# A change to a kernel

A Trainium2 kernel in raw Bass. Each change is traced through the code before it is run; then its result is given, and at the end why.

## The inputs

From the reference program:

~~~python
kernel_name = 'mk_flamingo_gated_d4_seqx_r8_a0c88b'
~~~

The reference program's inputs, by name, type and shape:

~~~text
x: float32 [8, 256, 128]
ctx_1024: float32 [8, 256, 128]
g_xattn: float32 [4]
g_ffn: float32 [4]
L0_xattn_random_features: float32 [8, 32]
L0_ffn_W_qkv: float32 [128, 384]
L0_ffn_b_qkv: float32 [384]
L0_ffn_W_gate: float32 [128, 8]
L0_ffn_b_gate: float32 [8]
L0_ffn_W_experts: float32 [8, 128, 128]
L0_ffn_b_experts: float32 [8, 128]
L1_xattn_Wq: float32 [128, 512]
L1_xattn_Wkv: float32 [128, 1024]
L1_xattn_Wout: float32 [512, 128]
L1_xattn_bout: float32 [128]
L1_ffn_w_router: float32 [128, 8]
L1_ffn_fc1_w: float32 [8, 128, 256]
L1_ffn_fc2_w: float32 [8, 128, 128]
L1_ffn_gate_w: float32 [128, 256]
L1_ffn_up_w: float32 [128, 256]
L1_ffn_down_w: float32 [256, 128]
L2_xattn_Wq: float32 [128, 128]
L2_xattn_bq: float32 [128]
L2_xattn_Wk: float32 [128, 128]
L2_xattn_bk: float32 [128]
L2_xattn_Wv: float32 [128, 128]
L2_xattn_bv: float32 [128]
L2_xattn_Wo: float32 [128, 128]
L2_xattn_bo: float32 [128]
L2_ffn_shared_w1: float32 [128, 512]
L2_ffn_shared_b1: float32 [512]
L2_ffn_shared_w2: float32 [512, 128]
L2_ffn_shared_b2: float32 [128]
L2_ffn_router_w: float32 [128, 8]
L2_ffn_router_b: float32 [8]
L2_ffn_exp_w1: float32 [8, 128, 512]
L2_ffn_exp_b1: float32 [8, 512]
L2_ffn_exp_w2: float32 [8, 512, 128]
L2_ffn_exp_b2: float32 [8, 128]
L3_xattn_Wq: float32 [128, 128]
L3_xattn_bq: float32 [128]
L3_xattn_Wk: float32 [128, 128]
L3_xattn_bk: float32 [128]
L3_xattn_Wv: float32 [128, 128]
L3_xattn_bv: float32 [128]
L3_xattn_Wo: float32 [128, 128]
L3_xattn_bo: float32 [128]
L3_ffn_sim_matrix: float32 [128, 16]
L3_ffn_gates: float32 [16]
L3_ffn_q_proj: float32 [16, 128, 128]
L3_ffn_k_proj: float32 [16, 128, 128]
L3_ffn_v_proj: float32 [16, 128, 128]
L3_ffn_o_proj: float32 [16, 128, 128]
~~~

## The kernel

This version passes the check below. Parts that the changes do not touch are left out, as marked.

~~~python
from contextlib import ExitStack
import numpy as np
import concourse.bass as bass
from concourse import mybir
F32, BF16 = mybir.dt.float32, mybir.dt.bfloat16
ACT = mybir.ActivationFunctionType
ALU = mybir.AluOpType
AX = mybir.AxisListType
NB, T, D = 8, 256, 128
P = 128
NT = T // P
H, HD = 16, 8
# ... lines 13 to 21 left out
RF_SCALE = float(D) ** -0.25
# ... lines 23 to 61 left out
        self.sem, self.n = sem, 0
# ... lines 63 to 88 left out
    def sem(self, name):
        if name not in self.sems:
            s = self.ctx.enter_context(self.nc.semaphore(name))
            self.first = s.num if self.first is None else min(self.first, s.num)
            self.last = s.num if self.last is None else max(self.last, s.num)
            self.sems[name] = s
        return self.sems[name]
# ... lines 96 to 107 left out
    def at(self, s, lag, r):
        u, rest = divmod(s - self.first - r, self.rounds)
        return u - lag if s >= self.first and rest == 0 and 0 <= u - lag < self.count else -1
    def close(self, s):
        return s - self.closing_from if s >= self.closing_from else -1
class TopSelect(Units):
# ... lines 114 to 173 left out
    def copy_pT(self, act, u):
# ... lines 175 to 177 left out
        self.k.nc.scalar.activation(self.pT[:, u % 2, :, :], self.banks[2][:, :], ACT.Copy).then_inc(self.pT_copied, 1)
class LayerNorm:
    def __init__(self, k, side, tag, x, bank):
        self.k, self.x, self.bank = k, x, bank
# ... lines 182 to 198 left out
    def pool(self, pool):
        pool.wait_ge(self.var_ready, 1)
        self.k.nc.gpsimd.tensor_tensor(self.rstd[:, :], self.var[:, :], self.k.half[:, 0:NT],
# ... lines 202 to 206 left out
    def act(self, act):
        act.wait_ge(self.turned, NT)
        self.k.nc.scalar.activation(self.yT[:, :], self.bank[:, 0:T], ACT.Copy).then_inc(self.yT_ready, 1)
class Performer(Units):
# ... lines 211 to 213 left out
        self.k, self.x, self.ctxT, self.ctx_tok, self.banks, self.load = k, x, ctxT, ctx_tok, banks, load
# ... lines 215 to 277 left out
    def act(self, act, s):
        nc, b = self.k.nc, self.banks
        if s == 1:
            self.ln.act(act)
            for half in range(2):
                act.wait_ge(self.proj_ready, 2 * half + 2)
                nc.scalar.activation(self.kf[:, 2 * half:2 * half + 2, :], b[2 + half][:, :], ACT.Exp, bias=self.k.kbias[:, 0:1],
                                     scale=RF_SCALE).then_inc(self.exp_ready, 1)
        if s == 2:
            for half in range(2):
                act.wait_ge(self.proj_ready, NG + 2 * half + 2)
                nc.scalar.activation(self.qf[:, 2 * half:2 * half + 2, :], b[half][:, :], ACT.Exp,
                                     scale=RF_SCALE).then_inc(self.exp_ready, 1)
        u = self.at(s, 1, 0)
        if u >= 0:
# ... lines 293 to 295 left out
            nc.scalar.activation(self.a[u % 4], b[u % 2][:, 0:3 * P], ACT.Copy).then_inc(self.a_copied, 1)
        u = self.at(s, 3, 0)
        if u >= 0 and u % HG == HG - 1:
            g = u // HG
            act.wait_ge(self.pv_done, 2 * g + 2)
            nc.scalar.activation(self.oT[:, g, :], b[2][:, (g % 2) * T:(g % 2 + 1) * T], ACT.Copy).then_inc(self.oT_copied, 1)
# ... lines 302 to 307 left out
    def pool(self, pool, s):
# ... lines 309 to 315 left out
        if s == 2:
            for half in range(2):
                pool.wait_ge(self.exp_ready, half + 1)
                v = self.kf[:, 2 * half:2 * half + 2, :]
# ... lines 320 to 352 left out
class HeadAttention(TopSelect):
# ... lines 354 to 356 left out
        self.k, self.x, self.banks, self.topk, self.layer, self.gate = k, x, banks, topk, layer, gate
# ... lines 358 to 437 left out
    def copy_pT(self, act, u):
# ... lines 439 to 441 left out
        self.k.nc.scalar.activation(self.pT[u % 4], self.banks[2][:, :].rearrange("p (k t) -> p k t", k=NT),
                                    ACT.Copy).then_inc(self.pT_copied, 1)
# ... lines 444 to 469 left out
    def act(self, act, s):
# ... lines 471 to 473 left out
        for what in self.projected(s):
            act.wait_ge(self.proj, self.order.index(what) + 1)
            if what == "v":
                e = nc.scalar.activation(self.v[:, :, :, 0:HD], b[3][:, 0:NT * D].rearrange("p (j h d) -> p j h d", j=NT, d=HD),
                                         ACT.Copy)
            elif what == "k":
                e = nc.scalar.activation(self.kT, b[2][:, 0:T], ACT.Identity, bias=self.k.w[f"bk{L}"])
            else:
                e = nc.scalar.activation(self.qT, b[0][:, 0:T], ACT.Identity, bias=self.k.bq_scaled[f"bq{L}"][:, :], scale=HD ** -0.5)
# ... lines 483 to 493 left out
        if u >= 0 and u % HG == HG - 1:
            g = u // HG
            act.wait_ge(self.pv_done, 2 * g + 2)
            nc.scalar.activation(self.oT[:, g, :], b[3][:, (g % 2) * T:(g % 2 + 1) * T], ACT.Copy).then_inc(self.oT_copied, 1)
        if self.close(s) == 3:
            act.wait_ge(self.o_turned, 1)
            nc.scalar.activation(self.otT[:, :], b[2][:, 0:T], ACT.Copy).then_inc(self.otT_ready, 1)
# ... lines 501 to 539 left out
class PlainHeads(Units):
    RING = 4
    def __init__(self, k, side, layer, x, ctxT, banks, tag, gate=None, router=None, before=None):
        self.name = f"heads{layer}"
        self.k, self.x, self.banks, self.layer, self.gate = k, x, banks, layer, gate
        self.before = before
# ... lines 546 to 668 left out
    def act(self, act, s):
# ... lines 670 to 672 left out
        for what in self.projected(s):
            act.wait_ge(self.proj, self.order.index(what) + 1)
            if what == "v":
                e = nc.scalar.activation(self.v[:, :, :, 0:HD], b[1][:, 0:NT * D].rearrange("p (j h d) -> p j h d", j=NT, d=HD),
                                         ACT.Copy)
            elif what == "k":
                e = nc.scalar.activation(self.kT, b[2][:, 0:T], ACT.Identity, bias=self.k.w[f"bk{L}"])
            else:
                e = nc.scalar.activation(self.qT, b[3][:, 0:T], ACT.Identity, bias=self.k.bq_scaled[f"bq{L}"][:, :], scale=HD ** -0.5)
# ... lines 682 to 696 left out
        if u >= 0:
# ... lines 698 to 700 left out
            nc.scalar.activation(self.pT[u % 4], b[2][:, :].rearrange("p (k t) -> p k t", k=NT), ACT.Copy).then_inc(self.pT_copied, 1)
        u = self.at(s, 3, 0)
        if u >= 0 and u % HG == HG - 1:
            g = u // HG
            act.wait_ge(self.pv_done, 2 * g + 2)
            nc.scalar.activation(self.oT[:, g, :], b[3][:, (g % 2) * T:(g % 2 + 1) * T], ACT.Copy).then_inc(self.oT_copied, 1)
        if self.close(s) == 3:
            act.wait_ge(self.o_turned, 1)
            nc.scalar.activation(self.otT[:, :], b[2][:, 0:T], ACT.Copy).then_inc(self.otT_ready, 1)
# ... lines 710 to 747 left out
class WideAttention(TopSelect):
# ... lines 749 to 751 left out
        self.k, self.x, self.ctxT, self.banks, self.gate = k, x, ctxT, banks, gate
# ... lines 753 to 830 left out
    def act(self, act, s):
        nc, b = self.k.nc, self.banks
        if s == 0:
            for half in range(2):
                act.wait_ge(self.proj, 2 * half + 2)
                nc.scalar.activation(self.kT[:, 2 * half:2 * half + 2, :], b[2 + half][:, :], ACT.Copy).then_inc(self.proj_copied, 1)
        if s == 1:
            self.ln.act(act)
            for j in range(NT):
                act.wait_ge(self.proj, 4 + j + 1)
                nc.scalar.activation(self.v[:, j, :, 0:HD1], b[2 + j][:, :].rearrange("p (h d) -> p h d", d=HD1),
                                     ACT.Copy).then_inc(self.proj_copied, 1)
        if s == 2:
            for half in range(2):
                act.wait_ge(self.proj, 6 + 2 * half + 2)
                nc.scalar.activation(self.qT[:, 2 * half:2 * half + 2, :], b[2 * half][:, :], ACT.Copy,
                                     scale=HD1 ** -0.5).then_inc(self.proj_copied, 1)
# ... lines 848 to 857 left out
        if u >= 0:
            act.wait_ge(self.rden_ready, u + 1)
            for j in range(NT):
                e = nc.scalar.activation(self.o[:, j, u * HD1:(u + 1) * HD1], b[3][:, j * (HD1 + 1):j * (HD1 + 1) + HD1],
                                         ACT.Copy, scale=self.rden[:, u, j:j + 1])
            e.then_inc(self.o_ready, 1)
        if self.close(s) == 0:
            for j in range(NT):
                act.wait_ge(self.back, j + 1)
                nc.scalar.activation(self.otT[:, j, :, :], b[2 * j][:, :], ACT.Copy).then_inc(self.otT_ready, 1)
# ... lines 868 to 895 left out
class Router:
    def __init__(self, k, side, tag, kind, lhsT, weight, bias, bank, t_bank):
        self.k, self.kind, self.lhsT, self.weight, self.bias, self.bank, self.t_bank = k, kind, lhsT, weight, bias, bank, t_bank
# ... lines 899 to 926 left out
    def act_turn(self, act):
        act.wait_ge(self.turned, 1)
        self.k.nc.scalar.activation(self.combT[:, :], self.t_bank[:, 0:T], ACT.Copy).then_inc(self.combT_ready, 1)
# ... lines 930 to 967 left out
class LinearExperts(Units):
    PART = 4
    def __init__(self, k, side, x, out, att, banks, gate, before):
        self.name = "linear"
        self.k, self.x, self.out, self.att, self.banks, self.gate, self.before = k, x, out, att, banks, gate, before
# ... lines 973 to 976 left out
        self.y_ps, self.bias_ps, self.acc_ready = k.sem(n + "y_ps"), k.sem(n + "bias_ps"), k.sem(n + "acc")
        self.parts = E8 // self.PART
        self.units(2, NT * self.parts, 1, 0, 1)
    def products(self, pe, u):
        j, part = divmod(u, self.parts)
        self.k.nc.tensor.matmul(self.banks[2 + part][:, :], self.yT[:, j * P:(j + 1) * P],
                                self.k.w["exp0"][:, part * 512:(part + 1) * 512], start=True, stop=True).then_inc(self.y_ps, 1)
    def pe(self, pe, s):
        nc, w, b = self.k.nc, self.k.w, self.banks
        if s == 0:
            self.att.pe_back(pe)
            for u in range(self.parts):
                self.products(pe, u)
        if s == 2:
            pe.wait_ge(self.att.o_ready, NT)
            for j in range(NT):
                mm = nc.tensor.matmul(b[0][:, j * D:(j + 1) * D], self.rt.combT[:, j * P:(j + 1) * P], w["bias0"],
                                      start=True, stop=True)
            mm.then_inc(self.bias_ps, 1)
        u = self.at(s, 1, 0) + self.parts
        if self.parts <= u < self.count:
            pe.wait_ge(self.acc_ready, self.PART * (u - self.parts + 1))
            self.products(pe, u)
    def act(self, act, s):
        pass
    def pool(self, pool, s):
        pass
    def dve(self, dve, s):
        nc = self.k.nc
        if s == 1:
            self.att.dve_normalise(dve)
        u = self.at(s, 0, 0)
        if u >= 0:
            j, part = divmod(u, self.parts)
            if u == 0:
                dve.wait_ge(self.att.o_ready, NT)
            dve.wait_ge(self.y_ps, u + 1)
            for i in range(self.PART):
                e = self.PART * part + i
                if u > 0 or i > 0:
                    dve.wait_ge(self.acc_ready, self.PART * u + i)
                first = self.att.o if e == 0 else self.acc
                nc.vector.scalar_tensor_tensor(out=self.acc[:, j, :], in0=self.banks[2 + part][:, i * D:(i + 1) * D],
                                               scalar=self.rt.comb[:, j, e:e + 1], in1=first[:, j, :], op0=ALU.mult,
                                               op1=ALU.add).then_inc(self.acc_ready, 1)
        if self.close(s) == 0:
            dve.wait_ge(self.acc_ready, E8 * NT)
            dve.wait_ge(self.bias_ps, 1)
            self.chain.link(dve, nc.vector.tensor_tensor(
                self.acc[:, :, :], self.acc[:, :, :], self.banks[0][:, 0:NT * D].rearrange("p (j d) -> p j d", j=NT), ALU.add))
            if self.before is not None:
                dve.wait_ge(self.before.stored, 16)
            self.chain.link(dve, nc.vector.scalar_tensor_tensor(out=self.out[:, :, :], in0=self.acc[:, :, :],
                                                                scalar=self.k.tg[:, self.gate:self.gate + 1], in1=self.x[:, :, :],
                                                                op0=ALU.mult, op1=ALU.add))
class WeightedSum:
    def __init__(self, k, side, tag, comb):
        self.k, self.comb = k, comb
        self.acc, self.part = k.sb(f"moe_acc{side}", [P, NT, D]), k.sb(f"moe_part{side}", [P, 2, NT, D])
        n = f"sum{side}{tag}_"
        self.taken, self.added = k.sem(n + "taken"), k.sem(n + "added")
    def act_first(self, y):
        self.k.nc.scalar.activation(self.acc[:, :, :], y, ACT.Copy).then_inc(self.taken, 1)
    def act_expert(self, act, e, y):
        if e >= 2:
            act.wait_ge(self.added, e - 1)
        for j in range(NT):
            ins = self.k.nc.scalar.activation(self.part[:, e % 2, j, :], y[:, j * D:(j + 1) * D], ACT.Copy,
                                              scale=self.comb[:, j, e:e + 1])
        ins.then_inc(self.taken, 1)
    def pool_expert(self, pool, e):
        pool.wait_ge(self.taken, e + 2)
        if e >= 1:
            pool.wait_ge(self.added, e)
        self.k.nc.gpsimd.tensor_tensor(self.acc[:, :, :], self.acc[:, :, :], self.part[:, e % 2, :, :],
                                       ALU.add).then_inc(self.added, 1)
class GatedExperts(Units):
    def __init__(self, k, side, x, banks, gate):
        self.name = "gated"
        self.k, self.x, self.banks, self.gate = k, x, banks, gate
        self.ln = LayerNorm(k, side, "a", x, banks[0])
        self.rt = Router(k, side, "a", "top", self.ln.yT, "router1", None, banks[2], banks[3])
        buf = Workspace(k, side)
        self.th, self.hT = buf.p[:, 0, :, :], buf.p[:, 1, :, :]
        self.sum = WeightedSum(k, side, "a", self.rt.comb)
# ... lines 1062 to 1068 stand in the diff
        pe.wait_ge(self.hT_ready, self.N)
        pe.wait_ge(self.sum.taken, E8 + 1)
    def pe(self, pe, s):
        nc, w, b = self.k.nc, self.k.w, self.banks
        if s == 1:
            self.ln.pe(pe)
        if s == 2:
            pe.wait_ge(self.ln.yT_ready, 1)
            self.rt.pe_logits(pe)
        u = self.at(s, 0, 0)
        if u >= 0:
            if u >= 2:
                pe.wait_ge(self.hT_ready, u - 1)
            if u < 2:
                pw, gw = w["gate_w"][:, u * D:(u + 1) * D], w["up_w"][:, u * D:(u + 1) * D]
            else:
                pw, gw = (w["fc1"][:, (2 * (u - 2) + i) * D:(2 * (u - 2) + i + 1) * D] for i in range(2))
            nc.tensor.matmul(b[u % 2][:, 0:T], pw, self.ln.yT[:, :], start=True, stop=True)
            nc.tensor.matmul(b[u % 2][:, T:2 * T], gw, self.ln.yT[:, :], start=True, stop=True).then_inc(self.h_ps, 1)
        if s == 5:
            self.rt.pe_turn(pe)
        u = self.at(s, 2, 0)
        if u == 1:
            pe.wait_ge(self.rt.combT_ready, 1)
            pe.wait_ge(self.hT_ready, 2)
            for j in range(NT):
                for c in range(2):
                    mm = nc.tensor.matmul(b[2][:, j * D:(j + 1) * D], self.hT[:, c, j * P:(j + 1) * P],
                                          w["down_w"][:, c * D:(c + 1) * D], start=(c == 0), stop=(c == 1))
            mm.then_inc(self.y_ps, 1)
        if u >= 2:
            pe.wait_ge(self.hT_ready, u + 1)
            if u >= 3:
                pe.wait_ge(self.sum.taken, u - 2)
            for j in range(NT):
                mm = nc.tensor.matmul(b[3 - u % 2][:, j * D:(j + 1) * D], self.hT[:, u % 2, j * P:(j + 1) * P],
                                      w["fc2"][:, (u - 2) * D:(u - 1) * D], start=True, stop=True)
            mm.then_inc(self.y_ps, 1)
    def act(self, act, s):
        nc = self.k.nc
        if s == 1:
            self.ln.act(act)
        if s == 3:
            self.rt.act_exp(act)
        if s == 5:
            self.rt.act_turn(act)
        u = self.at(s, 0, 0)
        if u >= 0:
            act.wait_ge(self.h_ps, u + 1)
# ... lines 1118 to 1123 stand in the diff
            self.sum.act_first(self.banks[2][:, 0:NT * D])
        if u >= 2:
            act.wait_ge(self.y_ps, u)
            self.sum.act_expert(act, u - 2, self.banks[3 - u % 2])
# ... lines 1128 to 1133 stand in the diff
    def dve(self, dve, s):
        nc, b = self.k.nc, self.banks
        if s == 0:
            self.ln.dve_stats(dve)
        if s == 1:
            self.ln.dve_scale(dve)
        if s == 3:
            self.rt.dve_max(dve)
        if s == 4:
            self.rt.dve_choose(dve)
        u = self.at(s, 1, 0)
        if u >= 0:
            dve.wait_ge(self.th_ready, u + 1)
# ... lines 1147 to 1157 stand in the diff
                                                                scalar=self.k.tg[:, self.gate:self.gate + 1], in1=self.x[:, :, :],
                                                                op0=ALU.mult, op1=ALU.add))
class GeluExperts(Units):
    def __init__(self, k, side, x, banks, gate, weights):
        self.name = "gelu"
        self.weights = weights
        self.k, self.x, self.banks, self.gate = k, x, banks, gate
        self.ln = LayerNorm(k, side, "c", x, banks[0])
        self.rt = Router(k, side, "b", "renorm", self.ln.yT, "router2", "br2", banks[2], banks[3])
        buf = Workspace(k, side)
        self.hT = [buf.kT, buf.qT]
        self.sum = WeightedSum(k, side, "b", self.rt.comb)
        n = f"gelu{side}_"
        self.chain = Chain(k.sem(n + "dve"))
        self.h_ps, self.hT_ready, self.y_ps = k.sem(n + "h_ps"), k.sem(n + "hT"), k.sem(n + "y_ps")
        self.N = 1 + E8
        self.units(3, self.N, 2, 4, 1)
    def pe(self, pe, s):
        nc, w, b = self.k.nc, self.k.w, self.banks
        if s == 1:
            self.ln.pe(pe)
        if s == 2:
            pe.wait_ge(self.ln.yT_ready, 1)
            self.rt.pe_logits(pe)
        u = self.at(s, 0, 0)
        if u >= 0:
            if u == 0 and self.weights is not None:
                pe.wait_ge(self.weights, 16)
            for c in range(FF2):
                if u >= 1 and c % 2 == 0:
                    pe.wait_ge(self.hT_ready, FF2 * (u - 1) + c + 2)
                mm = nc.tensor.matmul(b[c // 2][:, (c % 2) * T:(c % 2 + 1) * T], w["w1"][:, (u * FF2 + c) * 128:(u * FF2 + c + 1) * 128],
                                      self.ln.yT[:, :], start=True, stop=True)
                if c % 2 == 1:
                    mm.then_inc(self.h_ps, 1)
        if s == 5:
            self.rt.pe_turn(pe)
        u = self.at(s, 1, 1)
        if u >= 0:
            if u == 0:
                pe.wait_ge(self.rt.combT_ready, 1)
            if u >= 2:
                pe.wait_ge(self.sum.taken, u - 1)
            pe.wait_ge(self.hT_ready, FF2 * (u + 1))
            for j in range(NT):
                out = b[2 + u % 2][:, j * D:(j + 1) * D]
                if u == 0:
                    nc.tensor.matmul(out, self.rt.combT[:, j * P:(j + 1) * P], w["bias2"], start=True, stop=False)
                for c in range(FF2):
                    mm = nc.tensor.matmul(out, self.hT[u % 2][:, c, j * P:(j + 1) * P],
                                          w["w2"][:, (u * FF2 + c) * 128:(u * FF2 + c + 1) * 128],
                                          start=(u > 0 and c == 0), stop=(c == FF2 - 1))
            mm.then_inc(self.y_ps, 1)
    def act(self, act, s):
        nc = self.k.nc
        if s == 1:
            self.ln.act(act)
        if s == 3:
            self.rt.act_exp(act)
        if s == 5:
            self.rt.act_turn(act)
        u = self.at(s, 0, 0)
        if u >= 0:
            for c in range(FF2):
                act.wait_ge(self.h_ps, 2 * u + c // 2 + 1)
                if u >= 2 and c == 0:
                    act.wait_ge(self.y_ps, u - 1)
                nc.scalar.activation(self.hT[u % 2][:, c, :], self.banks[c // 2][:, (c % 2) * T:(c % 2 + 1) * T], ACT.Gelu,
                                     bias=self.k.w["b1"][:, u * FF2 + c:u * FF2 + c + 1]).then_inc(self.hT_ready, 1)
        u = self.at(s, 2, 0)
        if u == 0:
            act.wait_ge(self.y_ps, 1)
            self.sum.act_first(self.banks[2][:, 0:NT * D])
        if u >= 1:
            act.wait_ge(self.y_ps, u + 1)
            self.sum.act_expert(act, u - 1, self.banks[2 + u % 2])
    def pool(self, pool, s):
        if s == 0:
            self.ln.pool(pool)
        u = self.at(s, 2, 1)
# ... lines 1238 to 1254 left out
class MixedAttention(Units):
# ... lines 1256 to 1258 left out
        self.k, self.x, self.batch, self.bank, self.gate, self.weights = k, x, batch, bank, gate, weights
# ... lines 1260 to 1363 left out
    def act(self, act, s):
# ... lines 1365 to 1376 left out
        if s == 5:
            act.wait_ge(self.turned, 1)
            nc.scalar.activation(self.wT[:, :], b[:, 0:T], ACT.Copy).then_inc(self.wT_ready, 1)
        i = self.at(s, 0, 0)
        if i >= 0:
            act.wait_ge(self.wb_ps, i + 1)
            nc.scalar.activation(self.wb[:, 2 * i:2 * i + 2, :], b[:, :], ACT.Copy).then_inc(self.wb_ready, 1)
        if self.after_z(s) == self.PAIRS - 1:
            act.wait_ge(self.qkv_ps, 1)
            nc.scalar.activation(self.qT, b[:, 0:T], ACT.Copy, scale=D ** -0.5).then_inc(self.qkv_copied, 1)
            nc.scalar.activation(self.kT, b[:, T:2 * T], ACT.Copy).then_inc(self.qkv_copied, 1)
        c = self.close(s)
        if c == 0:
            act.wait_ge(self.qkv_ps, 2)
            nc.scalar.activation(self.v[:, :, :], b[:, 0:NT * D], ACT.Copy).then_inc(self.qkv_copied, 1)
# ... lines 1392 to 1396 left out
        if c == 4:
            act.wait_ge(self.pT_ps, 1)
            nc.scalar.activation(self.pT, b[:, :].rearrange("p (k t) -> p k t", k=NT), ACT.Copy).then_inc(self.pT_copied, 1)
        if c == 5:
            act.wait_ge(self.o_ps, 1)
            nc.scalar.activation(self.oT, b[:, 0:T], ACT.Copy).then_inc(self.o_copied, 1)
# ... lines 1403 to 1405 left out
    def pool(self, pool, s):
# ... lines 1407 to 1409 left out
        if s == 2:
            pool.wait_ge(self.rn_in, 1)
            nc.gpsimd.tensor_tensor(self.rn[:, :], self.ssq[:, :], self.k.half[:, 0:NT], ALU.pow).then_inc(self.rn_ready, 1)
# ... lines 1413 to 1546 left out
    assert order is None or [order.count(letter) for letter in "QPM"] == [len(lane) for lane in lanes + [[]]][0:3]
# ... lines 1548 to 1576 left out
def flamingo(nc, dram):
    with ExitStack() as ctx:
# ... lines 1579 to 1595 left out
        at = 0
# ... lines 1597 to 1608 left out
        k.half, k.tg, k.kbias = k.sb("minus_half", [P, E16]), k.sb("tanh_g", [P, 8]), k.sb("k_stab", [P, 1])
# ... lines 1610 to 1615 left out
        th = k.sb("setup_tanh", [P, E16])
# ... lines 1617 to 1628 left out
        with nc.Block() as block:
# ... lines 1630 to 1638 left out
            def _(pool):
                nc.gpsimd.memset(k.half[:, :], -0.5).then_inc(preset, 1)
# ... lines 1641 to 1651 left out
                nc.gpsimd.tensor_tensor(simn[:, :], simsq[:, :], k.half[:, :], ALU.pow).then_inc(simn_ready, 1)
            @block.vector
            def _(dve):
# ... lines 1655 to 1670 left out
                v.tensor_scalar(k.sig[:, :], th[:, :], 0.5, 0.5, ALU.mult, ALU.add)
# ... lines 1672 to 1686 left out
            def _(act):
                act.wait_ge(weights_in["const"], 16)
                nc.scalar.activation(k.ident16[:, :], k.w["ident"], ACT.Copy)
                nc.scalar.activation(k.part_rows16[:, :], k.w["part_rows"], ACT.Copy)
# ... lines 1691 to 1693 left out
                nc.scalar.activation(th[:, :], k.psum[3][:, 0:E16], ACT.Tanh, scale=0.5).then_inc(gates_th, 1)
# ... lines 1695 to 1778 left out
~~~

## The check

Each version is built for the chip and then run in the instruction-level simulator with its race detector on. The run must end, and the outputs must be finite and agree with the reference within bounds. A version can fail by a data race, a semaphore race, a deadlock, NaN or inf, wrong values, a read of memory that it has not written, or a refusal by the build. The simulator fills memory that was never written with NaN and refuses most reads of bytes that still belong to an earlier tile.

## Change 1, to the kernel above

~~~diff
--- before.py
+++ after.py
@@ -1062,7 +1062,7 @@
         n = f"moe{side}_"
         self.chain = Chain(k.sem(n + "dve"))
         self.h_ps, self.th_ready, self.u_ready = k.sem(n + "h_ps"), k.sem(n + "th"), k.sem(n + "u")
-        self.hT_ready, self.y_ps = k.sem(n + "hT"), k.sem(n + "y_ps")
+        self.hT_ready, self.y_ps, self.half_ready = k.sem(n + "hT"), k.sem(n + "y_ps"), k.sem(n + "half")
         self.N = 2 + E8
         self.units(3, self.N, 1, 3, 1)
     def wait_banks(self, pe):
@@ -1118,6 +1118,9 @@
             if u >= 2:
                 act.wait_ge(self.hT_ready, u - 1)
             nc.scalar.activation(self.th[:, u % 2, :], self.banks[u % 2][:, 0:T], ACT.Tanh, scale=0.5).then_inc(self.th_ready, 1)
+            if u >= 2:
+                act.wait_ge(self.y_ps, u - 2 if u > 3 else 1)
+            nc.scalar.activation(self.hT[:, u % 2, :], self.banks[u % 2][:, T:2 * T], ACT.Copy, scale=0.5).then_inc(self.half_ready, 1)
         u = self.at(s, 2, 0)
         if u == 1:
             act.wait_ge(self.y_ps, 1)
@@ -1128,6 +1131,12 @@
     def pool(self, pool, s):
         if s == 0:
             self.ln.pool(pool)
+        u = self.at(s, 1, 0)
+        if u >= 0:
+            pool.wait_ge(self.half_ready, u + 1)
+            pool.wait_ge(self.u_ready, u + 1)
+            hT = self.hT[:, u % 2, :]
+            self.k.nc.gpsimd.tensor_tensor(hT, hT, self.th[:, u % 2, :], ALU.mult).then_inc(self.hT_ready, 1)
         u = self.at(s, 3, 0)
         if u >= 2:
             self.sum.pool_expert(pool, u - 2)
@@ -1147,11 +1156,6 @@
             th = self.th[:, u % 2, :]
             nc.vector.scalar_tensor_tensor(out=th, in0=th, scalar=1.0, in1=b[u % 2][:, 0:T], op0=ALU.add,
                                            op1=ALU.mult).then_inc(self.u_ready, 1)
-            dve.wait_ge(self.u_ready, u + 1)
-            if u >= 2:
-                dve.wait_ge(self.y_ps, u - 2 if u > 3 else 1)
-            nc.vector.scalar_tensor_tensor(out=self.hT[:, u % 2, :], in0=th, scalar=0.5, in1=b[u % 2][:, T:2 * T],
-                                           op0=ALU.mult, op1=ALU.mult).then_inc(self.hT_ready, 1)
         if self.close(s) == 0:
             dve.wait_ge(self.sum.added, E8)
             self.chain.link(dve, nc.vector.scalar_tensor_tensor(out=self.x[:, :, :], in0=self.sum.acc[:, :, :],
~~~

### Trace

1. The hunks, all in `GatedExperts`.
- Hunk 1 adds the semaphore `half_ready`.
- Hunk 2 adds on ScalarE, in the unit `at(s, 0, 0)`, a wait on `y_ps` and a Copy with scale 0.5 from `banks[u % 2][:, T:2 * T]` into `hT[:, u % 2, :]`, incrementing `half_ready`.
- Hunk 3 adds on GpSimd, in the unit `at(s, 1, 0)`, waits on `half_ready` and `u_ready` and the product `hT = hT * th`, incrementing `hT_ready`.
- Hunk 4 removes from VectorE the waits on `u_ready` and `y_ps` and the product that wrote `hT` and incremented `hT_ready`.

2. Constants. `exp0` is cut in parts of 512 columns with `PART = 4`, and the name `E8` gives 8 experts, so `N = 10` and u runs 0 to 9. The body of `units(3, self.N, 1, 3, 1)` is left out; `GeluExperts` passes 2 in the third place and uses r = 1, so the third argument reads as `rounds`, here 1. Then `at(s, lag, 0)` is `s - first - lag`; call `t = s - first`.

3. Arithmetic and operands. Before: `th = (tanh(g/2) + 1) * g`, then `hT = th * 0.5 * up`. After: `hT = 0.5 * up`, then `hT = hT * th`. The product is the same, with at most one more rounding in the dtype of `hT`, whose declaration is left out. GpSimd touches only `hT` and `th`; `th` is written by ScalarE and both come from `buf.p` of `Workspace`, and `hT` is a matmul stationary operand, which must lie in SBUF. ScalarE reads PSUM and writes SBUF. Both are legal. `hT[:, u % 2, :]` is written by the Copy before GpSimd's read, closed by `pool.wait_ge(self.half_ready, u + 1)`.

4. Counts of `y_ps`. PE increments it once for down unit 1 (value 1) and once for each down unit v ≥ 2 (value v). Down unit v is issued at t = v + 2. Slot `hT[:, u % 2]` was last read by down unit u − 2 (or unit 1 for u = 2, 3).
- u = 2, 3: wait 1, exact.
- u = 4: last reader is down unit 2, value 2, wait 2.
- u = 9: last reader is unit 7, wait 7.
The overwrite of `hT` is ordered after PE's read.

5. Can the new ScalarE wait on `y_ps` block for ever? It now stands at t = u, one step earlier than on VectorE. ScalarE at t = 2 waits for `y_ps` ≥ 1, which PE gives at t = 3. PE's stream at t = 3 first runs h unit 3, waiting `hT_ready` ≥ 2. That needs GpSimd unit 1 (t = 2), which needs `half_ready` ≥ 2 (ScalarE t = 1) and `u_ready` ≥ 2 (VectorE t = 2, needing `th_ready` ≥ 2, ScalarE t = 1). All lie before the blocked point. Down unit 1 then waits on `combT_ready`, given by `act_turn` at s == 5 at the top of `act`. That depends on `first`.

6. The value of `first`. `LinearExperts` passes 2 first, and VectorE's normalise is at s == 1 with units after it; `GeluExperts` passes 3. In `GatedExperts` the logits are at s == 2, and h units need `yT` from s == 1. The first argument 3 reads as `first = 3`. Then t = 2 is s = 5, and `if s == 5: self.rt.act_turn(act)` is issued ahead of the unit u = 2 in the same step. `act_turn` waits `turned`, from `pe_turn` at PE s == 5, behind h unit 2, which waits `hT_ready` ≥ 1 (GpSimd t = 1). No cycle: `combT_ready` comes before the blocking wait.

7. Later trips. ScalarE t = 4 waits `y_ps` ≥ 2, down unit 2 at PE t = 4. Ahead of it PE runs h unit 4, waiting `hT_ready` ≥ 3, GpSimd unit 2 at t = 3, needing `half_ready` ≥ 3 from ScalarE t = 2. Available. ScalarE t = 5 waits 3: PE t = 5 needs `hT_ready` ≥ 4 and `taken` ≥ 1 (`act_first` at ScalarE t = 3). GpSimd t = 5 runs unit 4, then `pool_expert(0)` needing `taken` ≥ 2 from ScalarE t = 4. ScalarE t = 6 `act_expert(2)` waits `added` ≥ 1 from GpSimd t = 5. Every wait points to an earlier step of another engine or earlier in the same step. How the other lane's phases interleave on the queues is left out.

8. Reuse of the PSUM bank and of `th`. PE overwrites `b[u % 2]` after `hT_ready` ≥ u − 1, that is GpSimd unit u − 2, which waited `half_ready` (ScalarE's read done) and `u_ready` (VectorE's read done). The Tanh overwrites `th` after the same count, and GpSimd is now its last reader. Both close on `wait_ge(self.hT_ready, u - 1)`. `wait_banks` with `hT_ready` ≥ N closes the same way.

9. Neighbours of the new Copy on bank `b[u % 2]`. The Tanh of unit u increments `th_ready`; VectorE passes `dve.wait_ge(self.th_ready, u + 1)` and reads `in1=b[u % 2][:, 0:T]`. With T = 256 fp32, columns 0 to 255 and 256 to 511 together fill one 2 KiB bank, all 128 partitions. ScalarE's next instruction reads `banks[u % 2][:, T:2 * T]`. Is it ordered with VectorE's read?
- u = 0: the Copy has no wait at all after the Tanh; VectorE waits only on `th_ready` ≥ 1, not on `half_ready`.
- u = 1: the same on bank 1.
- u ≥ 2: the Copy waits on `y_ps`, which depends on GpSimd unit u − 2 (unit 1 for u = 2), not on VectorE's unit u.
No line orders them. Previously ScalarE's only read of the bank ended before `th_ready`, and both later reads were on VectorE. The Trainium skill, page "PSUM — Partial Sum Buffer", states that two different engines on one bank and quadrant at once raise a collision, a ScalarE read against a VectorE read included, also on disjoint columns. At u = 0 both instructions are released by the completion of the same Tanh and overlap.

10. Semaphore races. `half_ready` has one incrementing engine in order; `hT_ready` moves wholly to GpSimd; `u_ready` keeps one producer. Lines that clear semaphores between phases are left out; `sem` widens `first` and `last` for the new name.

11. Weighing. Values, slot reuse and waits close. The one fault is in step 9: ScalarE's Copy and VectorE's `scalar_tensor_tensor` read the same PSUM bank with nothing ordering them, from the first unit on. The forecast is a PSUM bank conflict reported as a data race at u = 0; a pass remains possible if read against read goes unflagged.

Verdict before the run: it fails with a data race (chance of passing: 22 in 100).

### Result

The version failed with a data race.

~~~text
PsumBankConflict: PSUM bank conflict (core 0): DVE READ(bank0) and the earlier Activation READ(bank0) both use PSUM bank 0, partitions 0-31, and nothing orders them: the earlier instruction is Activation instruction #247 and engine DVE is only synchronized with Activation instructions through #246.
Prior Instruction I-3382 : ACT Activation out=[dt.float32@att_pP_set+512:[[1024, 128], [1, 256]]] in=[dt.float32@bank0_set+256:[[512, 128], [1, 256]], 0, 0.5, 0] func=ActivationFunctionType.Copy  update:S[moeP_half]++1
Current Instruction I-3873 : DVE TensorScalarPtr wait:S[moeP_th]>=1 out=[dt.float32@att_pP_set:[[1024, 128], [1, 256]]] in=[dt.float32@att_pP_set:[[1024, 128], [1, 256]], 1, dt.float32@bank0_set:[[512, 128], [1, 256]]] op0=AluOpType.add reverse0=False op1=AluOpType.mult reverse1=False apply_transpose=False is_tensor_scalar_addr=False is_scalar_tensor_tensor=True is_tensor_tensor_scan=False negate_second_output=False  update:S[moeP_u]++1
~~~

## Trying a fix

Step 9 found this fault: the new Copy, `I-3382` on ScalarE, reads `bank0_set+256`, while VectorE's `I-3873` reads `bank0_set` behind only `S[moeP_th]>=1`. The later `moeP_half` increment is unwaited. A wait on `u_ready`, with the Copy one step later, orders every unit.

~~~diff
--- before.py
+++ after.py
@@ -1119,4 +1119,7 @@
                 act.wait_ge(self.hT_ready, u - 1)
             nc.scalar.activation(self.th[:, u % 2, :], self.banks[u % 2][:, 0:T], ACT.Tanh, scale=0.5).then_inc(self.th_ready, 1)
+        u = self.at(s, 1, 0)
+        if u >= 0:
+            act.wait_ge(self.u_ready, u + 1)
             if u >= 2:
                 act.wait_ge(self.y_ps, u - 2 if u > 3 else 1)
~~~

VectorE's read completes before `u_ready` reaches u + 1, so the Copy follows it on either bank; PE's overwrite still waits through `half_ready` and `hT_ready`. In lane order the Copy of u = 2 now shares a step with down unit 1, instead of waiting a step ahead. The new risk is a deadlock through left-out lane interleaving or a race on `buf.p` with an earlier phase; neither looks likely. Chance of passing: 85 in 100.

The patched version passed the check.

The run confirms that no bank conflict or second fault shows; the patched version was not run on a chip. The patch cures the fault: it orders the Copy after VectorE's read of the same bank, and issues it one step later. "The later `moeP_half` increment is unwaited" is false: GpSimd waits on `half_ready`; VectorE does not. The forecast's lane risk and its `buf.p` risk rest on left-out lines. Another place to mend is a wait on `half_ready` before VectorE's read.

## Why change 1 failed

The rule is the Trainium skill's, page "PSUM — Partial Sum Buffer": two different engines may not access one bank × quadrant at once, read against read and disjoint columns included.

In the passing kernel the Tanh, which raises `th_ready`, was ScalarE's last read of that bank in the unit, and the upper half was read on VectorE.

A chip would likely be harmed: that page reports `PSUM_COLLISION`, status 1004, and mostly wrong data for colliding readers when the accesses overlap, which is likely here (not run on a chip).

The trace in hindsight. Step 9 decided it. One phrase there is false: "both instructions are released by the completion of the same Tanh". Only VectorE waits on `th_ready`; the Copy merely follows the Tanh in ScalarE's queue, behind `act.wait_ge(self.h_ps, u + 1)`.

Steps 2 and 6 guessed `rounds` = 1, `first` = 3 and `E8` = 8, whose definitions are left out; the trips of steps 4, 5 and 7 rest on those guesses, and step 10 on unprinted clears. Step 7's "Every wait points to an earlier step of another engine or earlier in the same step" does not hold for all units: by step 5, ScalarE at t = 2 waits for what PE gives at t = 3, and it is step 5's chain that rules out a cycle there.

The result settles step 11's doubt, since read against read is flagged, and step 3's: `hT` is float32. The trace named no second fault, and the patched version showed none.

To carry over. When a PSUM read moves to another engine, list every other engine that reads or writes that bank × quadrant, other columns included, and check that for each pair of accesses a wait, or a chain of waits, puts one after the completion of the other, in either order.
